# A change to a kernel

A Trainium2 kernel in Tile. Each change is traced through the code before it is run; then its result is given, and at the end why.

## The inputs

The reference program's inputs, by name, type and shape:

~~~text
x: float32 [32, 112, 256]
ctx_1024: float32 [32, 375, 256]
L0_attn_W_qkv: float32 [256, 768]
L0_attn_W_out: float32 [256, 256]
L0_xattn_Wq: float32 [256, 256]
L0_xattn_Wkv: float32 [256, 512]
L0_xattn_Wo: float32 [256, 256]
L0_xattn_rel_bias: float32 [32, 16]
L0_ffn_router_w: float32 [8, 256]
L0_ffn_gate_w: float32 [8, 256, 512]
L0_ffn_gate_b: float32 [8, 512]
L0_ffn_up_w: float32 [8, 256, 512]
L0_ffn_up_b: float32 [8, 512]
L0_ffn_down_w: float32 [8, 512, 256]
L0_ffn_down_b: float32 [8, 256]
~~~

## The kernel

This version passes the check below. Parts that the changes do not touch are left out, as marked.

~~~python
from contextlib import ExitStack
from functools import partial
import numpy as np
import concourse.bass as bass
import concourse.tile as tile
from concourse import mybir
from concourse.masks import make_identity
from concourse._compat import with_exitstack
F32 = mybir.dt.float32
I32 = mybir.dt.int32
AF = mybir.ActivationFunctionType
ALU = mybir.AluOpType
AX = mybir.AxisListType
PSUM = bass.MemoryType.PSUM
DRAM = bass.MemoryType.DRAM
B, S, D = 32, 112, 256
H, DH = 16, 16
K = 375
WINDOW = 64
NBUCKET = 32
E, FF = 8, 512
P = 128
GB = 4
NG = B // GB
GT = GB * S
KC = 125
NKC = K // KC
NC2 = D // P
NFC = FF // P
NREL = S + K - 1
MASKED = -1.0e30
FAR = 3.0e38
EPS = 1e-5
NX = 5
NWARM = 24
LAG = 4
CAP = B * S
EARLY = 6
NFIRST = 10
NPAIR = 14
NHALF = 15
NT = NPAIR + NHALF
NB = 2 * NPAIR + NHALF
TOK = B * S
ROW = D + 1 + E
NONE = E * CAP
IN_ORDER = {mybir.EngineType.PE, mybir.EngineType.DVE, mybir.EngineType.Activation}
FILLS = 28
WROW = NC2 * FF * 2 + NFC * D + 2 * NFC
def _bucket(rel):
    n = abs(rel)
    starts = (12, 16, 23, 32, 46, 64, 91)
    b = n if n < 8 else 8 + sum(n >= s for s in starts)
    return b + (16 if rel > 0 else 0)
def _one_hot_buckets():
    t = np.zeros((NBUCKET, NREL), np.float32)
    for j in range(NREL):
        t[_bucket(K - 1 - j), j] = 1.0
    return t
def _head_parity():
    odd = (np.arange(P) // DH) % 2
    return np.stack([1 - odd, odd], 1).astype(np.float32)
# ... lines 63 to 80 left out
):
    nc = tc.nc
    const = ctx.enter_context(tc.tile_pool(name="const", bufs=1))
    resid = ctx.enter_context(tc.tile_pool(name="resid", bufs=1))
    slots = ctx.enter_context(tc.tile_pool(name="slots", bufs=1, space=DRAM))
    xs = {}
    taken = resid.tile([P, E], F32, name="taken")
    xslots = slots.tile([NONE + 1, ROW], F32, name="xslots")
    def load_x(g):
        xs[g] = resid.tile([S, GB, D], F32, tag="x", name=f"x{g}", bufs=NX)
        nc.sync.dma_start(xs[g], x[g * GB:(g + 1) * GB].rearrange("b s d -> s b d"))
    load_x(0)
    ident = const.tile([P, P], F32, name="ident")
    make_identity(nc, ident)
    par = const.tile([P, 2], F32, name="par")
    nc.sync.dma_start(par, parity)
    loose = {}
    def pool_order():
        traced = nc.cur_bb.bb.instructions
        mark, before_these, these, group = traced[-1], [], [], None
        def queue():
# ... lines 102 to 106 left out
            for ins in traced[k:]:
# ... lines 108 to 113 left out
                for other in before_these:
                    tc.add_manual_dep(
# ... lines 116 to 122 left out
    keep = ctx.enter_context(tc.tile_pool(name="keep", bufs=1))
    small = ctx.enter_context(tc.tile_pool(name="small", bufs=3))
    dram = ctx.enter_context(tc.tile_pool(name="dram", bufs=1, space=DRAM))
    ps_sc = ctx.enter_context(tc.tile_pool(name="ps_sc", bufs=4, space=PSUM))
    ps_tr = ctx.enter_context(tc.tile_pool(name="ps_tr", bufs=2, space=PSUM))
    ps_pj = ctx.enter_context(tc.tile_pool(name="ps_pj", bufs=2, space=PSUM))
    def whole(name, shape, pattern, base=0, channel=0):
        i = keep.tile(shape, I32, tag="whole", name=f"{name}_i")
        nc.gpsimd.iota(i, pattern=pattern, base=base, channel_multiplier=channel)
        f = keep.tile(shape, F32, name=name)
        nc.gpsimd.tensor_copy(f, i)
        return f
    def over(v, shape, axis):
        return v.unsqueeze(axis).to_broadcast(shape)
    def row_of(ap):
        return bass.IndirectOffsetOnAxis(ap=ap, axis=0)
    with ExitStack() as att, ExitStack() as own_att:
        wpool = att.enter_context(tc.tile_pool(name="wpool", bufs=1))
        one = att.enter_context(tc.tile_pool(name="one", bufs=1))
        two = att.enter_context(tc.tile_pool(name="two", bufs=2))
        selfp = own_att.enter_context(tc.tile_pool(name="selfp", bufs=1, side="right"))
        def weight(name, ap, n, pool=wpool):
            t = pool.tile([P, NC2, n], F32, tag=name, name=name)
            nc.sync.dma_start(t, ap.rearrange("(c p) n -> p c n", p=P))
            return t
        w_qkv_sb = weight("w_qkv_sb", w_qkv, 3 * D, selfp)
        w_out_sb = weight("w_out_sb", w_out, D, selfp)
        hot = two.tile([NBUCKET, NREL], F32, tag="ct", name="hot")
        nc.sync.dma_start(hot, one_hot)
        rb = wpool.tile([NBUCKET, H], F32, name="rb")
# ... lines 153 to 156 left out
        rw_sb = keep.tile([P, NC2, 32], F32, name="rw_sb")
        db_sb = keep.tile([64, D], F32, name="db_sb")
        gates_sb = keep.tile([S, 2, 2, 32], F32, name="gates_sb")
# ... lines 160 to 166 left out
        neghalf = keep.tile([S, GB], F32, name="neghalf")
        nc.gpsimd.memset(neghalf, -0.5)
        normed = {}
        def first_norm():
            xg = xs[0]
            st = small.tile([S, GB, nc.vector.BN_STATS_DIM], F32, tag="st", name="st_first")
            mv = small.tile([S, GB, nc.vector.BN_AGGR_DIM], F32, tag="mv", name="mv_first")
            rstd = small.tile([S, GB], F32, tag="rstd", name="rstd_first")
            shift = small.tile([S, GB], F32, tag="shift", name="shift_first")
            xn = selfp.tile([S, GB, D], F32, tag="xn", name="xn_first")
            pairs = slice(0, 2), slice(2, 4)
            for two_ in pairs:
                for b in range(GB)[two_]:
                    nc.vector.bn_stats(out=st[:, b, :], in_=xg[:, b, :])
                    nc.vector.bn_aggr(out=mv[:, b, :], in_=st[:, b, :])
                nc.gpsimd.tensor_scalar(rstd[:, two_], mv[:, two_, 1], EPS, None, op0=ALU.add)
                nc.gpsimd.tensor_tensor(
                    rstd[:, two_], rstd[:, two_], neghalf[:, two_], op=ALU.pow
                )
            for two_ in pairs:
                nc.vector.scalar_tensor_tensor(
                    shift[:, two_], mv[:, two_, 0], -1.0, rstd[:, two_],
                    op0=ALU.mult, op1=ALU.mult,
                )
                even, odd = range(GB)[two_]
                nc.scalar.activation(
                    xn[:, even, :], xg[:, even, :], AF.Identity,
                    bias=shift[:, even:even + 1], scale=rstd[:, even:even + 1],
                )
                nc.vector.tensor_scalar(
                    xn[:, odd, :], xg[:, odd, :], rstd[:, odd:odd + 1], shift[:, odd:odd + 1],
                    op0=ALU.mult, op1=ALU.add,
                )
            normed[0, 1] = [xn]
        warm = ps_pj.tile([P, P], F32, tag="pj", name="warm")
        for _ in range(NWARM):
            nc.tensor.matmul(warm, ident, ident, start=True, stop=True)
        first_norm()
        wmask = selfp.tile([S, S], F32, name="wmask")
        nc.gpsimd.memset(wmask, 0.0)
        nc.gpsimd.affine_select(
            out=wmask, in_=wmask, compare_op=ALU.is_ge, fill=MASKED,
            base=0, pattern=[[-1, S]], channel_multiplier=1,
        )
        nc.gpsimd.affine_select(
            out=wmask, in_=wmask, compare_op=ALU.is_gt, fill=MASKED,
            base=WINDOW, pattern=[[1, S]], channel_multiplier=-1,
        )
        before = keep.tile([S, E, E], F32, name="before")
        nc.gpsimd.memset(before, 1.0)
        nc.gpsimd.affine_select(
            out=before, in_=before, compare_op=ALU.is_gt, fill=0.0,
            base=0, pattern=[[1, E], [-1, E]], channel_multiplier=0,
        )
        earlier = keep.tile([S, S], F32, name="earlier")
        nc.gpsimd.memset(earlier, 1.0)
        nc.gpsimd.affine_select(
            out=earlier, in_=earlier, compare_op=ALU.is_gt, fill=0.0,
            base=0, pattern=[[1, S]], channel_multiplier=-1,
        )
        ones = keep.tile([S, P], F32, name="ones")
# ... lines 228 to 230 left out
        zeros = wpool.tile([P, ROW], F32, name="zeros")
# ... lines 232 to 236 left out
        bias = wpool.tile([S, H, K], F32, name="bias")
        def spread_bias():
            vps = ps_pj.tile([P, 512], F32, tag="pj", name="vps")
            nc.tensor.matmul(vps[:H, :NREL], rb, hot, start=True, stop=True)
            by_rel = two.tile([H, NREL], F32, tag="ct", name="by_rel")
            nc.vector.tensor_copy(by_rel, vps[:H, :NREL])
            by_rel_d = dram.tile([H, NREL], F32, name="by_rel_d")
# ... lines 244 to 252 left out
        def follow(ins, others, reason):
            for other in others:
                tc.add_manual_dep(
                    ins, other.name,
                    mybir.DependencyInfo(mybir.DependencyClass.Sync, mybir.DependencyReason.DATA),
                    reason=reason,
                )
        def padded(name, rows, n, pool=wpool):
            t = pool.tile([rows, n, H, 2 * DH], F32, name=name)
            nc.gpsimd.memset(t, 0.0)
            nc.gpsimd.memset(t[:, :, :, DH:DH + 1], 1.0)
            return t
        v_self = padded("v_self", S, GB, selfp)
        outs = [one.tile([P, 2, 2, NC2, P], F32, name=f"outs{i}") for i in range(2)]
        for t in outs:
            nc.gpsimd.memset(t[:, :, :, :, S:], 1.0)
        v_cross = [padded(f"v_cross{i}", KC, NKC) for i in range(2)]
        self_in, cross_q, keys, turned, avs = {}, {}, {}, {}, {}
        def norm(g, n):
            xg = xs[g]
            st = small.tile([S, GB, nc.vector.BN_STATS_DIM], F32, tag="st", name=f"st{g}_{n}")
            mv = small.tile([S, GB, nc.vector.BN_AGGR_DIM], F32, tag="mv", name=f"mv{g}_{n}")
            rstd = small.tile([S, GB], F32, tag="rstd", name=f"rstd{g}_{n}")
            shift = small.tile([S, GB], F32, tag="shift", name=f"shift{g}_{n}")
            tag, width = ("xr", ROW) if n == 3 else ("xn", D)
            xn = (keep if n == 3 else selfp).tile([S, GB, width], F32, tag=tag, name=f"xn{g}_{n}")
            for b in range(GB):
                nc.vector.bn_stats(out=st[:, b, :], in_=xg[:, b, :])
                nc.vector.bn_aggr(out=mv[:, b, :], in_=st[:, b, :])
            nc.gpsimd.tensor_scalar(rstd, mv[:, :, 1], EPS, None, op0=ALU.add)
            nc.gpsimd.tensor_tensor(rstd, rstd, neghalf, op=ALU.pow)
            nc.gpsimd.tensor_tensor(shift, mv[:, :, 0], rstd, op=ALU.mult)
            nc.gpsimd.tensor_scalar(shift, shift, -1.0, None, op0=ALU.mult)
            normed[g, n] = xn, rstd, shift
        def scale(g, n, b2):
            xn, rstd, shift = normed[g, n][:3]
            for b in (2 * b2, 2 * b2 + 1):
                nc.scalar.activation(
                    xn[:, b, :D], xs[g][:, b, :], AF.Identity,
                    bias=shift[:, b:b + 1], scale=rstd[:, b:b + 1],
                )
            if b2 == 1:
                normed[g, n] = [xn]
        def norm_t(g, n, c):
            if c == 0:
                normed[g, n].append(keep.tile([P, NC2, GT], F32, tag="xnT", name=f"xnT{g}_{n}"))
            xn, xnT = normed[g, n]
            tp = ps_pj.tile([P, GB, S], F32, tag="pj", name=f"tp{g}_{n}_{c}")
            for b in range(GB):
                nc.tensor.transpose(tp[:, b, :], xn[:, b, c * P:(c + 1) * P], ident[:S, :S])
            nc.scalar.copy(xnT[:, c, :], tp.rearrange("p b s -> p (b s)"))
        def project(ps, w, xT):
            for k in range(NC2):
                nc.tensor.matmul(ps, w[:, k, :], xT[:, k, :], start=(k == 0), stop=(k == NC2 - 1))
        def by_parity(dst, ps):
            for p in range(2):
                nc.scalar.mul(dst[:, p, :], ps, par[:, p:p + 1])
        def self_q(g, c):
            q = selfp.tile([P, GT], F32, tag=f"q_self{c}", name=f"q_self{g}_{c}")
            ps = ps_pj.tile([P, GT], F32, tag="pj", name=f"qps{g}_{c}")
            project(ps, w_qkv_sb[:, :, c * P:(c + 1) * P], normed[g, 1][1])
            nc.scalar.mul(q, ps, DH ** -0.5)
            self_in[g, c] = [q]
        def self_k(g, c):
            k = selfp.tile([P, 2, GT], F32, tag=f"k_self{c}", name=f"k_self{g}_{c}")
            ps = ps_pj.tile([P, GT], F32, tag="pj", name=f"kps{g}_{c}")
            project(ps, w_qkv_sb[:, :, D + c * P:D + (c + 1) * P], normed[g, 1][1])
            by_parity(k, ps)
            self_in[g, c].append(k)
        def heads(v):
            return v.rearrange("q (h d) -> q h d", d=DH)
        def self_v(g, b2):
            xnT = normed[g, 1][1]
            ps = ps_pj.tile([S, 2, D], F32, tag="pj", name=f"vps{g}_{b2}")
            for i in range(2):
                b = 2 * b2 + i
                for k in range(NC2):
                    nc.tensor.matmul(
# ... lines 331 to 333 left out
            nc.scalar.copy(
                v_self[:, 2 * b2:2 * b2 + 2, :, 0:DH],
                ps.rearrange("q i (h d) -> q i h d", d=DH),
            )
        def cross_queries(g, c):
            if c == 0:
                cross_q[g] = two.tile([P, NC2, 2, GT], F32, tag="q_cross", name=f"q_cross{g}")
            ps = ps_pj.tile([P, GT], F32, tag="pj", name=f"q2ps{g}_{c}")
            project(ps, wq_sb[:, :, c * P:(c + 1) * P], normed[g, 2][1])
            by_parity(cross_q[g][:, c], ps)
        def load_context(g, b):
            ct = two.tile([P, NC2, K], F32, tag="ct", name=f"ct{g}_{b}")
            nc.sync.dma_start(ct, ctx_t[g * GB + b].rearrange("(c p) k -> p c k", p=P))
            keys[g, b] = [ct]
        def cross_k(g, b, c):
            if c == 0:
                keys[g, b].append(two.tile([P, NC2, K], F32, tag="kT", name=f"kT{g}_{b}"))
            ct, kT = keys[g, b]
            ps = ps_pj.tile([P, K], F32, tag="pj", name=f"k2ps{g}_{b}_{c}")
            project(ps, wkv_sb[:, :, c * P:(c + 1) * P], ct)
            nc.scalar.copy(kT[:, c, :], ps)
        def cross_v(g, b, js):
            ct = keys[g, b][0]
            ps = ps_pj.tile([KC, len(js), D], F32, tag="pj", name=f"v2ps{g}_{b}_{js[0]}")
# ... lines 358 to 367 left out
        def scores(cross, selfs):
            name = "_".join(str(v) for part in (cross or (), *selfs) for v in part)
            w = two.tile([S, 4, K + S], F32, tag="w", name=f"w{name}", bufs=3)
            low = small.tile([S, 3, 4], F32, tag="low", name=f"low{name}")
            at = K if cross else 0
            sc = [ps_sc.tile([S, 512], F32, tag="sc", name=f"sc{name}_{r}") for r in range(4)]
            if cross:
                g, b, s = cross
                c, p = divmod(s, 2)
                kT, q = keys[g, b][1], cross_q[g]
                for r in range(4):
                    rows = slice(32 * r, 32 * r + 32)
# ... lines 380 to 383 left out
            if selfs:
# ... lines 385 to 388 left out
                for r in range(4):
                    rows = slice(32 * r, 32 * r + 32)
                    nc.tensor.matmul(
                        sc[r][:, at:at + n * S].rearrange("q (p k) -> q p k", p=n),
                        q[rows, at_b], k[rows, p:p + n, at_b], start=True, stop=True,
                    )
            spans = []
            if cross:
                spans.append((0, K))
            spans += [(at + i * S, at + (i + 1) * S) for i in range(len(selfs))]
            for r in range(4):
                for i, (lo, hi) in enumerate(spans):
                    if cross and i == 0:
                        c, p = divmod(cross[2], 2)
                        add = bias[:, 8 * c + 2 * r + p, :]
                    else:
                        add = wmask
                    nc.vector.tensor_tensor_reduce(
                        out=w[:, r, lo:hi], in0=sc[r][:, lo:hi], in1=add,
                        scale=-1.0, scalar=FAR, op0=ALU.add, op1=ALU.min,
                        accum_out=low[:, i, r:r + 1],
                    )
            for i, (lo, hi) in enumerate(spans):
# ... lines 412 to 414 left out
                )
            return w
        def weigh(cross, selfs, j, w):
            n = NKC if cross else 0
            if j == 0:
                name = "_".join(str(v) for part in (cross or (), *selfs) for v in part)
                wT = two.tile([KC, NKC + 1, 4, S], F32, tag="wT", name=f"wT{name}", bufs=3)
                if cross:
                    turned["c", *cross] = wT, 0
                for i, part in enumerate(selfs):
                    turned["s", *part] = wT, n + i
            wT, _ = turned[("c", *cross) if cross else ("s", *selfs[0])]
            lo, m = (j * KC, KC) if j < n else (n * KC + (j - n) * S, S)
            kind = "c" if j < n else "s"
            tp = ps_tr.tile([KC, 4, S], F32, tag="tr", name=f"{kind}tr{wT.name}_{j}")
            for r in range(4):
                nc.tensor.transpose(tp[:m, r, :], w[:, r, lo:lo + m], ident[:S, :S])
            nc.scalar.activation(wT[:m, j], tp[:m], AF.Exp, scale=-1.0)
        def average(half, cross, own):
            sides = [("c", cross)] * bool(cross) + [("s", own)] * bool(own)
            av = ps_pj.tile(
# ... lines 436 to 458 left out
        def divide(cross, own):
            out_t, n = avs[cross, own], bool(cross) + bool(own)
            by_q = one.tile([P, 2, 2, 8, 2 * DH], F32, tag="by_q", name=f"by_q{len(queries)}")
# ... lines 462 to 466 left out
            tot = small.tile([P, 32], F32, tag="tot_av", name=f"tot_av{len(queries)}")
# ... lines 468 to 473 left out
        def turn(cross, own):
            out_t, by_q, n = avs[cross, own], queries[cross, own], bool(cross) + bool(own)
            for i in range(n):
                nc.vector.transpose(
                    out_t[:, i, 0].rearrange("q c k -> q (c k)"),
                    by_q[:, i, :, :, 0:DH].rearrange("q p m d -> q m p d"),
                )
        def attended(cross, own):
# ... lines 482 to 484 left out
            ps = ps_pj.tile([S, len(sides), D], F32, tag="pj", name=f"ops{name}")
# ... lines 486 to 496 left out
        def logits(g):
            xnT = normed[g, 3][1]
            ps = ps_pj.tile([P, S], F32, tag="pj", name=f"lgps{g}")
            for k in range(NC2):
                for b in range(GB):
                    nc.tensor.matmul(
                        ps[32 * b:32 * b + 32, :], rw_sb[:, k, :], xnT[:, k, b * S:(b + 1) * S],
                        start=(k == 0), stop=(k == NC2 - 1),
                    )
            lT = small.tile([P, S], F32, tag="lT", name=f"lT{g}", bufs=1)
            nc.scalar.copy(lT, ps)
            probs[g] = lT
        def choose(g):
            ps = ps_pj.tile([S, GB, 32], F32, tag="pj", name=f"lg{g}")
            nc.tensor.transpose(ps.rearrange("s b e -> s (b e)"), probs[g], ident)
            lg = ps[:, :, :E]
            top = small.tile([S, GB], F32, tag="top", name=f"top{g}")
            pr = small.tile([S, GB, E], F32, tag="pr", name=f"pr{g}")
            nc.vector.tensor_reduce(top, lg, AX.X, ALU.max)
            nc.vector.tensor_tensor(
                pr, lg, top.unsqueeze(2).to_broadcast([S, GB, E]), op=ALU.subtract
            )
            nc.scalar.activation(pr, pr, AF.Exp)
            probs[g] = [pr]
        def rank(g):
            pr = probs[g][0]
            tot = small.tile([S, GB], F32, tag="tot", name=f"tot{g}")
# ... lines 524 to 530 left out
            gt = small.tile(four, F32, tag="gt", name=f"gt{g}", bufs=1)
            eq = small.tile(four, F32, tag="eq", name=f"eq{g}", bufs=1)
# ... lines 533 to 535 left out
        def front(g):
            pr, gt, eq = probs[g]
            nc.gpsimd.tensor_tensor(
                eq, eq, before.unsqueeze(1).to_broadcast(four), op=ALU.mult
            )
            nc.gpsimd.tensor_tensor(gt, gt, eq, op=ALU.add)
        def gate(g):
            pr, gt, _ = probs.pop(g)
            rank = small.tile([S, GB, E], F32, tag="rank", name=f"rank{g}")
            nc.vector.tensor_reduce(rank, gt, AX.X, ALU.add)
            picks = small.tile([S, 2, GB, E], F32, tag="picks", name=f"picks{g}")
            nc.gpsimd.tensor_scalar(picks[:, 0], rank, 0.5, None, op0=ALU.is_lt)
            nc.gpsimd.tensor_scalar(picks[:, 1], rank, 1.5, None, op0=ALU.is_lt)
            nc.gpsimd.tensor_tensor(pr, pr, picks[:, 1], op=ALU.mult)
            picked[g] = picks
            gates_of[g] = pr
        def weight_gates(g):
            pr = gates_of[g]
            tot2 = small.tile([S, GB], F32, tag="tot", name=f"tot2{g}")
# ... lines 555 to 569 left out
        def count(g):
            count = ps_pj.tile([P, 2, GB * E], F32, tag="pj", name=f"count{g}")
# ... lines 572 to 574 left out
            row = small.tile([S, GB, E], F32, tag="row", name=f"row{g}")
# ... lines 576 to 582 left out
        def address(g):
            row, picks = rows_of[g], picked.pop(g)
            part = small.tile([S, 2, GB, E], F32, tag="part", name=f"part{g}")
            at = small.tile([S, 2, GB], F32, tag="at", name=f"at{g}")
            for k in range(2):
                nc.gpsimd.tensor_tensor(part[:, k], row, picks[:, k], op=ALU.mult)
            nc.gpsimd.tensor_tensor(part[:, 1], part[:, 1], part[:, 0], op=ALU.subtract)
            nc.vector.tensor_reduce(at, part, AX.X, ALU.add)
            to = small.tile([S, 2, GB], I32, tag="to", name=f"to{g}")
            nc.vector.tensor_copy(to, at)
            rows_of[g] = to
        def send(g, b):
            to, xn = rows_of[g], normed[g, 3][0]
            for k in range(2):
                sent = nc.gpsimd.indirect_dma_start(
                    out=xslots, out_offset=bass.IndirectOffsetOnAxis(
                        ap=to[:, k, b:b + 1], axis=0),
                    in_=xn[:, b, :], in_offset=None,
                )
                tc.declare_no_dep(sent.ins, group="sent", reason="rows differ")
                tc.add_to_no_dep_group("sent", sent.ins)
                all_sent.append(sent.ins)
                loose[sent.ins.name] = "sent"
        def blank(i, after):
            n = NONE // FILLS
            part = xslots[i * n:(i + 1) * n, :].rearrange("(p n) d -> p n d", p=P)
            filled = nc.sync.dma_start(part, zeros.unsqueeze(1).to_broadcast([P, n // P, ROW]))
            follow(filled.ins, [scored[after]], "not sooner")
        turned_gates = {}
        def turn_gates(g):
            tp = ps_pj.tile([64, 2, S], F32, tag="pj", name=f"gtp{g}")
            for i in range(2):
                nc.tensor.transpose(
                    tp[:, i, :], gates_sb[:, i].rearrange("s b e -> s (b e)"), ident[:S, :S]
                )
            gT = small.tile([64, 2, S], F32, tag="gT", name=f"gT{g}", bufs=1)
            nc.scalar.copy(gT, tp)
            turned_gates[g] = gT
        def down_bias(g):
            gT = turned_gates.pop(g)
            ps = [ps_pj.tile([S, 2, D], F32, tag="pj", name=f"dbps{g}_{b2}") for b2 in range(2)]
# ... lines 624 to 641 left out
        slot_at = keep.tile([P, NB], F32, name="slot_at")
        beyond = keep.tile([P, NB], F32, name="beyond")
        for at_blocks, n, m in ((pairs, NPAIR, 2), (singles, NHALF, 1)):
            for t, step, base in ((slot_at, m * P, 0), (beyond, 0, TOK)):
                i = keep.tile([P, n, m], I32, tag="whole", name=f"of{m}_{base}_i")
# ... lines 647 to 652 left out
        upto = keep.tile([P, E, E], F32, name="upto")
# ... lines 654 to 658 left out
        plans = {}
        def tmp(name, shape, tag=None, **kw):
            return keep.tile(shape, F32, tag=tag or name, name=f"{name}{len(plans)}", **kw)
        def marks(v, edges_, op, name):
            n = edges_.shape[-1]
            fills = tmp(f"fills_{name}", [P, E, n], "large")
            out_ = tmp(name, [P, E], bufs=2)
            nc.vector.tensor_tensor(fills, over(v, [P, E, n], 2), edges_, op=op)
            nc.vector.tensor_reduce(out_, fills, AX.X, ALU.add)
            return out_
        def lay_out(which, npair, nhalf, start, have, pairs_of, blocks_of):
# ... lines 670 to 675 left out
            def in_order(k, counts):
                sums = tmp("sums", [P, E, E])
                nc.vector.tensor_tensor(sums, over(counts, [P, E, E], 1), upto, op=ALU.mult)
                nc.vector.tensor_reduce(ends[:, k], sums, AX.X, ALU.add)
                nc.vector.tensor_tensor(begins[:, k], ends[:, k], counts, op=ALU.subtract)
# ... lines 681 to 687 left out
            if nhalf:
# ... lines 689 to 694 left out
                nc.vector.tensor_scalar(
                    behind[:, 1], behind[:, 1], float(P), None, op0=ALU.mult
                )
                yield
            own, past = tmp("own", [P, nt, E], bufs=2), tmp("past", [P, nt, E], "large")
            values = {"shift": tmp("shift_by", [P, 2, E]), "rest": tmp("rest_by", [P, 2, E])}
            for k, n, tiles_at, m in kinds:
                by = [P, n, E]
# ... lines 703 to 709 left out
                nc.vector.tensor_tensor(
                    values["shift"][:, k], start, behind[:, k], op=ALU.subtract
                )
                nc.vector.tensor_tensor(values["rest"][:, k], have, behind[:, k], op=ALU.add)
# ... lines 714 to 717 left out
            weigh_i = keep.tile([P, nt], I32, tag="weigh", name=f"weigh{which}", bufs=2)
            nc.vector.tensor_scalar(
                expert, expert, float(E - 1), float(P), op0=ALU.min, op1=ALU.mult
            )
            nc.vector.tensor_scalar(weigh_i, expert, lane[:, 0:1], None, op0=ALU.add)
            of_tile = {}
            for name in ("shift", "rest"):
                part = tmp(f"part_of_{name}", [P, nt, E], "large")
                for k, n, tiles_at, m in kinds:
                    nc.vector.tensor_tensor(
                        part[:, tiles_at], own[:, tiles_at],
                        over(values[name][:, k], [P, n, E], 1), op=ALU.mult,
                    )
                of_tile[name] = tmp(f"{name}_of", [P, nt])
# ... lines 732 to 734 left out
            there, rows = tmp("there", [P, nb]), tmp("rows", [P, nb])
            for out_, op, v in ((there, ALU.is_lt, "rest"), (rows, ALU.add, "shift")):
                for k, n, tiles_at, m in kinds:
                    at = slice(k * 2 * npair, k * 2 * npair + n * m)
                    of = slice(k * 2 * NPAIR, k * 2 * NPAIR + n * m)
                    nc.vector.tensor_tensor(
                        out_[:, at].rearrange("p (i h) -> p i h", h=m),
                        slot_at[:, of].rearrange("p (i h) -> p i h", h=m),
                        over(of_tile[v][:, tiles_at], [P, n, m], 2), op=op,
                    )
            nc.vector.scalar_tensor_tensor(
                rows, rows, float(-NONE), there, op0=ALU.add, op1=ALU.mult
            )
            rows_i = keep.tile([P, nb], I32, tag="rows_i", name=f"rows_i{which}", bufs=2)
            nc.vector.tensor_scalar(rows_i, rows, float(NONE), None, op0=ALU.add)
            aside = tmp("aside", [P, nb], bufs=2)
            nc.vector.tensor_scalar(aside, there, -1.0, 1.0, op0=ALU.mult, op1=ALU.add)
            for k, n, tiles_at, m in kinds:
                at = slice(k * 2 * npair, k * 2 * npair + n * m)
                of = slice(k * 2 * NPAIR, k * 2 * NPAIR + n * m)
                nc.vector.tensor_tensor(aside[:, at], aside[:, at], beyond[:, of], op=ALU.mult)
            plans[which] = weigh_i, rows_i, aside, own, paired
        def first_plan():
            have = tmp("have", [P, E], bufs=2)
            nc.vector.tensor_tensor(have, taken, region, op=ALU.subtract)
            full = marks(have, edges[:, :, 2::2], ALU.is_ge, "pairs_of")
            yield
            yield from lay_out(0, NFIRST, 0, region, have, full, None)
        def later_plan():
            done = plans[0][4]
            start, have = tmp("start", [P, E]), tmp("have", [P, E], bufs=2)
            nc.vector.scalar_tensor_tensor(
                start, done, float(2 * P), region, op0=ALU.mult, op1=ALU.add
            )
            nc.vector.tensor_tensor(have, taken, start, op=ALU.subtract)
            blocks_of = marks(have, edges, ALU.is_gt, "blocks_of")
            pairs_of = marks(blocks_of, evens, ALU.is_ge, "pairs_of")
            yield
            yield from lay_out(1, NPAIR, NHALF, start, have, pairs_of, blocks_of)
        order = [(0, i, 2 * i, 2) for i in range(NFIRST)]
        halves = 0
        for i in range(NPAIR):
            order.append((1, i, 2 * i, 2))
            while halves * NPAIR < (i + 1) * NHALF:
                order.append((1, NPAIR + halves, 2 * NPAIR + halves, 1))
                halves += 1
        pool_of, fetched = {}, {}
        def fetch(k):
            which, i, first, n = order[k]
            weigh_i, rows_i = plans[which][:2]
            early = k < 2
            w = pool_of["early" if early else "wts"].tile(
                [P, WROW], F32, tag="w", name=f"w{k}", bufs=2 if early else 5
            )
            nc.gpsimd.indirect_dma_start(
                out=w, out_offset=None, in_=expert_w, in_offset=row_of(weigh_i[:, i:i + 1])
            )
            xg = pool_of["early" if early else "work"].tile(
                [P, 2, ROW], F32, tag="xg", name=f"xg{k}", bufs=2 if early else 5
            )
            for h in range(n):
                got = nc.gpsimd.indirect_dma_start(
                    out=xg[:, h, :], out_offset=None, in_=xslots,
                    in_offset=row_of(rows_i[:, first + h:first + h + 1]),
                )
                follow(got.ins, all_sent[:2 * B * EARLY // NG] if which == 0 else all_sent, "rows")
            fetched[k] = w, xg
        def target(k):
            which, i, first, n = order[k]
            aside, own = plans[which][2:4]
            xg, work = fetched[k][1], pool_of["work"]
            to = work.tile([P, 2], I32, tag="to", name=f"to{k}")
            gates = work.tile([P, 2, E], F32, tag="gates", name=f"gates{k}")
            gate = work.tile([P, 2], F32, tag="gate", name=f"gate{k}")
            nc.vector.tensor_tensor(
                to[:, :n], xg[:, :n, D], aside[:, first:first + n], op=ALU.add
            )
            nc.vector.tensor_tensor(
                gates[:, :n], xg[:, :n, D + 1:], over(own[:, i], [P, n, E], 1), op=ALU.mult
            )
            nc.vector.tensor_reduce(gate[:, :n], gates[:, :n], AX.X, ALU.add)
            return to, gate
        def tiles_of(k):
            return pool_of["work" if k else "early"]
        def once(k, n=1):
            return {} if k else {"bufs": n}
        def hidden_of(k):
            return tiles_of(k).tile([P, NFC, 2 * P], F32, tag="hid", name=f"hid{k}", **once(k))
        def turned_in(k):
            n, xg = order[k][3], fetched[k][1]
            tp = ps_tr.tile([P, NC2, 2 * P], F32, tag="tr", name=f"xtp{k}")
            for c in range(NC2):
                for h in range(n):
                    nc.tensor.transpose(
                        tp[:, c, h * P:(h + 1) * P], xg[:, h, c * P:(c + 1) * P], ident
                    )
            xT = tiles_of(k).tile([P, NC2, 2 * P], F32, tag="xT", name=f"xT{k}", **once(k))
            nc.vector.tensor_copy(xT[:, :, :n * P], tp[:, :, :n * P])
            return xT
        def hidden(k, xT, hid, f):
            st, w = order[k][3] * P, fetched[k][0]
            bias_at = 2 * NC2 * FF + NFC * D
            ps = ps_sc.tile([P, 2, 2 * P], F32, tag="sc", name=f"gu{k}_{f}")
            for m in range(2):
                for c in range(NC2):
                    lo = (m * NC2 + c) * FF + f * P
                    nc.tensor.matmul(
                        ps[:, m, :st], w[:, lo:lo + P], xT[:, c, :st],
                        start=(c == 0), stop=(c == NC2 - 1),
                    )
            sil = tiles_of(k).tile([P, 2 * P], F32, tag="sil", name=f"sil{k}_{f}", **once(k, 2))
            nc.scalar.activation(
                sil[:, :st], ps[:, 0, :st], AF.Silu, bias=w[:, bias_at + f:bias_at + f + 1]
            )
            nc.vector.scalar_tensor_tensor(
                hid[:, f, :st], ps[:, 1, :st], w[:, bias_at + NFC + f:bias_at + NFC + f + 1],
                sil[:, :st], op0=ALU.add, op1=ALU.mult,
            )
        def down(k, hid, to, gate):
            n, w = order[k][3], fetched.pop(k)[0]
            py = ps_pj.tile([P, 2, D], F32, tag="pj", name=f"py{k}")
            for h in range(n):
# ... lines 857 to 862 left out
            y = pool_of["work"].tile([P, 2, D], F32, tag="y", name=f"y{k}")
            for h in range(n):
                nc.scalar.mul(y[:, h, :], py[:, h, :], gate[:, h:h + 1])
                added = nc.gpsimd.indirect_dma_start(
                    out=out, out_offset=row_of(to[:, h:h + 1]), in_=y[:, h, :], in_offset=None,
                    compute_op=ALU.add,
                )
# ... lines 870 to 874 left out
        def begin():
            begun.extend((turned_in(0), hidden_of(0)))
        def go_on(f):
            hidden(0, *begun, f)
        def experts():
            fetch(2)
            pending = None
            for k in range(len(order)):
                if k + 3 < len(order):
                    fetch(k + 3)
                if k:
                    hid = hidden_of(k)
                    for f in range(NFC):
                        hidden(k, xT, hid, f)
                        if f == 1:
                            yield
                else:
                    hid = begun[1]
                    yield
                to, gate = target(k)
                yield
                if k + 1 < len(order):
                    xT = turned_in(k + 1)
                if pending is not None:
                    down(*pending)
                pending = (k, hid, to, gate)
                if k == len(order) - 2:
                    down(*pending)
                    pending = None
            down(*pending)
        steps, averages, items = {}, {}, {}
        def put(slot, fn, *args):
            steps.setdefault(slot, []).append(partial(fn, *args))
        late = {}
        def put_late(slot, fn, *args):
            late.setdefault(slot, []).append(partial(fn, *args))
        def put_norm(norm_at, norm_t_at, g, n):
            put_late(norm_at - 1, norm, g, n)
            for c in range(NC2):
                put(norm_at + 1, scale, g, n, c)
            for c in range(NC2):
                put(norm_t_at, norm_t, g, n, c)
        def put_self_inputs(g, norm_at, norm_t_at, at, v_at):
            put_norm(norm_at, norm_t_at, g, 1)
            for c in range(NC2):
                put(at[c], self_q, g, c)
                put(at[c], self_k, g, c)
                put(v_at[c], self_v, g, c)
        def put_queries(g, norm_at, norm_t_at, q_at):
            put_norm(norm_at, norm_t_at, g, 2)
            for c in range(NC2):
                put(q_at + c, cross_queries, g, c)
        def put_route(g, norm_at, norm_t_at):
            put_norm(norm_at, norm_t_at, g, 3)
            put(norm_t_at + 1, logits, g)
            for i, fn in enumerate((choose, rank, front, gate, weight_gates, count, address)):
                put_late(norm_t_at + 1 + i, fn, g)
            for b in range(GB):
                put(norm_t_at + 8 + b, send, g, b)
            put(norm_t_at + 7, turn_gates, g)
            put_late(norm_t_at + 9, down_bias, g)
        lead = 20
        slot_of = {}
        def place(slot, kind, *parts):
            cross, selfs = items.get(slot, (None, []))
            if kind == "c":
                cross = parts[0]
            else:
                selfs = list(parts)
            items[slot] = cross, selfs
            for part in parts:
                slot_of[kind, *part] = slot
        base = {g: lead + g * 4 * GB for g in range(NG + 1)}
        for b in range(GB):
            for c in range(NC2):
                for g, first in ((0, 0), (1, 9)):
                    place(first + 2 * b + c, "s", (g, b, 2 * c), (g, b, 2 * c + 1))
            for s in range(4):
                for g in range(NG):
                    place(base[g] + 4 * b + s, "c", (g, b, s))
                for g in range(2, NG):
                    place(base[g - 2] + LAG + 4 * b + s, "s", (g, b, s))
        for half in range(2):
            for kind in "cs":
                for g in range(NG):
                    for b in range(GB):
                        slot = slot_of[kind, g, b, 2 * half + 1] + 3
                        averages.setdefault((slot, half), {})[kind] = g, b
        for (slot, half), sides in averages.items():
            if half == 1:
                both = sides.get("c"), sides.get("s")
                put_late(slot, divide, *both)
                put_late(slot + 1, turn, *both)
                put_late(slot + 2, attended, *both)
        for i in range(FILLS):
            after = divmod(i // 4, GB) + (i % 4,)
            put(slot_of["c", *after], blank, i, after)
        batches = [(g, b) for g in range(NG) for b in range(GB)]
        for i, gb in enumerate(batches):
            prior = [slot_of["c", *batches[i - 1], s] for s in range(4)] if i else [15, 16, 17, 18]
            put(slot_of["c", *batches[i - 2], 1] if i > 1 else 0, load_context, *gb)
            put(prior[1], cross_k, *gb, 0)
            put(prior[2], cross_k, *gb, 1)
            put(prior[3], cross_v, *gb, (0, 1))
            put(slot_of["c", *gb, 0], cross_v, *gb, (2,))
        for c in range(NC2):
            put(-2, norm_t, 0, 1, c)
            for fn in (self_q, self_k):
                put(c - 1, fn, 0, c)
            put(c, self_v, 0, c)
        put(-1, spread_bias)
        put_self_inputs(1, 0, 5, (7, 8), (10, 11))
        put_queries(0, 14, 17, 18)
        for g in range(NG):
            if g:
                put_route(g - 1, base[g] + 6, base[g] + 9)
            if g + 1 < NG:
                put_queries(g + 1, base[g] + 10, base[g] + 13, base[g] + 14)
            if g + 2 < NG:
                put_self_inputs(
                    g + 2, base[g] - 2, base[g] + 1, (base[g] + 2, base[g] + LAG),
                    (base[g] + 6, base[g] + 7),
                )
            if g >= NX:
                put(base[g - NX + 1] + 22, load_x, g)
        put_route(NG - 1, base[NG] + 5, base[NG] + 8)
        free_self, free_all = base[NG - 1], base[NG] + 5
        plan_at = {base[EARLY + 1] + 4: first_plan, base[NG] + 14: later_plan}
        for k in range(2):
            put(base[EARLY + 1] + 12 + k, fetch, k)
        put(base[NG] + 1, begin)
        put(base[NG] + 2, go_on, 0)
        steps[base[NG] + 3].insert(0, partial(go_on, 1))
        put(base[NG] + 3, go_on, 2)
        put_late(base[NG] + 4, go_on, 3)
        made = {}
        with tc.manual_schedule(engines=IN_ORDER):
            queue_pool = pool_order()
            def do(part):
                part()
                queue_pool()
            planning, tiles = iter(()), iter(())
            for slot in range(min(steps), max(steps) + 1):
                if slot == free_self:
                    own_att.close()
                    pool_of["early"] = ctx.enter_context(
                        tc.tile_pool(name="early", side="right", reuse_waits="tile")
                    )
                if slot == free_all:
                    att.close()
                    for name, bufs in (("wts", 5), ("work", 3)):
                        pool_of[name] = ctx.enter_context(
                            tc.tile_pool(name=name, bufs=bufs, reuse_waits="tile")
                        )
                    tiles = experts()
                if slot in plan_at:
                    planning = plan_at[slot]()
                if slot in items:
                    made[slot] = scores(*items[slot])
# ... lines 1034 to 1052 left out
                for fn in late.get(slot, []):
                    do(fn)
                next(planning, None)
                next(tiles, None)
                queue_pool()
            for _ in planning:
                next(tiles, None)
                queue_pool()
            for _ in tiles:
                queue_pool()
            queue_pool()
def kernel(**inputs):
# ... lines 1065 to 1067 left out
    def rows(w):
        n = w.shape[-1]
        return w.reshape(E, -1, P, n).transpose(0, 2, 1, 3).reshape(E * P, -1)
    expert_w = np.concatenate([
        rows(a["L0_ffn_gate_w"]), rows(a["L0_ffn_up_w"]), rows(a["L0_ffn_down_w"]),
        rows(a["L0_ffn_gate_b"][..., None]), rows(a["L0_ffn_up_b"][..., None]),
    ], 1)
    feeds = [
# ... lines 1076 to 1091 left out
    for name, v in feeds:
        v = np.ascontiguousarray(v)
        arrays[f"in_{name}_dram"] = v
        args.append(
            nc.dram_tensor(
# ... lines 1097 to 1099 left out
    args.append(nc.dram_tensor("out_0_dram", (TOK + 2 * P, D), F32, kind="ExternalOutput").ap())
# ... lines 1101 to 1105 left out
~~~

## The check

Each version is built for the chip and then run in the instruction-level simulator with its race detector on. The run must end, and the outputs must be finite and agree with the reference within bounds. A version can fail by a data race, a semaphore race, a deadlock, NaN or inf, wrong values, a read of memory that it has not written, or a refusal by the build. The simulator fills memory that was never written with NaN and refuses most reads of bytes that still belong to an earlier tile. Tile gives a tile its slot at its first write; tiles of one tag take their slots in the order in which the code first writes them, while other ready work may be reordered; a deadlock over slots is found when the kernel is built. The race detector takes semaphore waits and drains, with what follows from them, as order. Queue order serves between TensorE's matmuls and transposes, except in the row-tile case below; on another engine it does not order a compute instruction's write after an earlier compute instruction's read, whatever the distance. It also counts as data races, when nothing orders them, two engines on one PSUM bank and 32-partition quadrant, reads included; two matmuls from different row tiles of one tiling mode into one bank and quadrant; and two Pool instructions in which different Q7 cores both read or both write the same 16 partitions, the cores being counted from each operand's start partition. A wait on an engine's compute instruction covers its earlier compute instructions. Most reads of SBUF or PSUM bytes last written under another tensor's name are refused, padding included.

## Change 1, to the kernel above

~~~diff
--- before.py
+++ after.py
@@ -268,24 +268,33 @@
             nc.gpsimd.memset(t[:, :, :, :, S:], 1.0)
         v_cross = [padded(f"v_cross{i}", KC, NKC) for i in range(2)]
         self_in, cross_q, keys, turned, avs = {}, {}, {}, {}, {}
-        def norm(g, n):
+        def norm(g, n, b2):
             xg = xs[g]
-            st = small.tile([S, GB, nc.vector.BN_STATS_DIM], F32, tag="st", name=f"st{g}_{n}")
-            mv = small.tile([S, GB, nc.vector.BN_AGGR_DIM], F32, tag="mv", name=f"mv{g}_{n}")
+            if b2 == 0:
+                normed[g, n] = (
+                    small.tile([S, GB, nc.vector.BN_STATS_DIM], F32, tag="st", name=f"st{g}_{n}"),
+                    small.tile([S, GB, nc.vector.BN_AGGR_DIM], F32, tag="mv", name=f"mv{g}_{n}"),
+                )
+            st, mv = normed[g, n]
+            for b in (2 * b2, 2 * b2 + 1):
+                nc.vector.bn_stats(out=st[:, b, :], in_=xg[:, b, :])
+                nc.vector.bn_aggr(out=mv[:, b, :], in_=st[:, b, :])
+            if b2 == 0:
+                return
             rstd = small.tile([S, GB], F32, tag="rstd", name=f"rstd{g}_{n}")
             shift = small.tile([S, GB], F32, tag="shift", name=f"shift{g}_{n}")
-            tag, width = ("xr", ROW) if n == 3 else ("xn", D)
-            xn = (keep if n == 3 else selfp).tile([S, GB, width], F32, tag=tag, name=f"xn{g}_{n}")
-            for b in range(GB):
-                nc.vector.bn_stats(out=st[:, b, :], in_=xg[:, b, :])
-                nc.vector.bn_aggr(out=mv[:, b, :], in_=st[:, b, :])
             nc.gpsimd.tensor_scalar(rstd, mv[:, :, 1], EPS, None, op0=ALU.add)
             nc.gpsimd.tensor_tensor(rstd, rstd, neghalf, op=ALU.pow)
             nc.gpsimd.tensor_tensor(shift, mv[:, :, 0], rstd, op=ALU.mult)
             nc.gpsimd.tensor_scalar(shift, shift, -1.0, None, op0=ALU.mult)
-            normed[g, n] = xn, rstd, shift
+            normed[g, n] = rstd, shift
         def scale(g, n, b2):
-            xn, rstd, shift = normed[g, n][:3]
+            if b2 == 0:
+                tag, width = ("xr", ROW) if n == 3 else ("xn", D)
+                pool = keep if n == 3 else selfp
+                xn = pool.tile([S, GB, width], F32, tag=tag, name=f"xn{g}_{n}")
+                normed[g, n] = xn, *normed[g, n]
+            xn, rstd, shift = normed[g, n]
             for b in (2 * b2, 2 * b2 + 1):
                 nc.scalar.activation(
                     xn[:, b, :D], xs[g][:, b, :], AF.Identity,
@@ -304,9 +313,12 @@
         def project(ps, w, xT):
             for k in range(NC2):
                 nc.tensor.matmul(ps, w[:, k, :], xT[:, k, :], start=(k == 0), stop=(k == NC2 - 1))
-        def by_parity(dst, ps):
-            for p in range(2):
-                nc.scalar.mul(dst[:, p, :], ps, par[:, p:p + 1])
+        def by_parity(dst, ps, at_once=False):
+            nc.scalar.mul(dst[:, 0, :], ps, par[:, 0:1])
+            if at_once:
+                nc.vector.tensor_scalar(dst[:, 1, :], ps, par[:, 1:2], None, op0=ALU.mult)
+            else:
+                nc.scalar.mul(dst[:, 1, :], ps, par[:, 1:2])
         def self_q(g, c):
             q = selfp.tile([P, GT], F32, tag=f"q_self{c}", name=f"q_self{g}_{c}")
             ps = ps_pj.tile([P, GT], F32, tag="pj", name=f"qps{g}_{c}")
@@ -317,7 +329,7 @@
             k = selfp.tile([P, 2, GT], F32, tag=f"k_self{c}", name=f"k_self{g}_{c}")
             ps = ps_pj.tile([P, GT], F32, tag="pj", name=f"kps{g}_{c}")
             project(ps, w_qkv_sb[:, :, D + c * P:D + (c + 1) * P], normed[g, 1][1])
-            by_parity(k, ps)
+            by_parity(k, ps, g == 0)
             self_in[g, c].append(k)
         def heads(v):
             return v.rearrange("q (h d) -> q h d", d=DH)
@@ -340,7 +352,7 @@
                 cross_q[g] = two.tile([P, NC2, 2, GT], F32, tag="q_cross", name=f"q_cross{g}")
             ps = ps_pj.tile([P, GT], F32, tag="pj", name=f"q2ps{g}_{c}")
             project(ps, wq_sb[:, :, c * P:(c + 1) * P], normed[g, 2][1])
-            by_parity(cross_q[g][:, c], ps)
+            by_parity(cross_q[g][:, c], ps, g == 0)
         def load_context(g, b):
             ct = two.tile([P, NC2, K], F32, tag="ct", name=f"ct{g}_{b}")
             nc.sync.dma_start(ct, ctx_t[g * GB + b].rearrange("(c p) k -> p c k", p=P))
@@ -779,9 +791,9 @@
                 order.append((1, NPAIR + halves, 2 * NPAIR + halves, 1))
                 halves += 1
         pool_of, fetched = {}, {}
-        def fetch(k):
+        def fetch_weights(k):
             which, i, first, n = order[k]
-            weigh_i, rows_i = plans[which][:2]
+            weigh_i = plans[which][0]
             early = k < 2
             w = pool_of["early" if early else "wts"].tile(
                 [P, WROW], F32, tag="w", name=f"w{k}", bufs=2 if early else 5
@@ -789,6 +801,11 @@
             nc.gpsimd.indirect_dma_start(
                 out=w, out_offset=None, in_=expert_w, in_offset=row_of(weigh_i[:, i:i + 1])
             )
+            fetched[k] = [w]
+        def fetch_rows(k):
+            which, i, first, n = order[k]
+            rows_i = plans[which][1]
+            early = k < 2
             xg = pool_of["early" if early else "work"].tile(
                 [P, 2, ROW], F32, tag="xg", name=f"xg{k}", bufs=2 if early else 5
             )
@@ -798,7 +815,10 @@
                     in_offset=row_of(rows_i[:, first + h:first + h + 1]),
                 )
                 follow(got.ins, all_sent[:2 * B * EARLY // NG] if which == 0 else all_sent, "rows")
-            fetched[k] = w, xg
+            fetched[k].append(xg)
+        def fetch(k):
+            fetch_weights(k)
+            fetch_rows(k)
         def target(k):
             which, i, first, n = order[k]
             aside, own = plans[which][2:4]
@@ -908,14 +928,13 @@
         late = {}
         def put_late(slot, fn, *args):
             late.setdefault(slot, []).append(partial(fn, *args))
-        def put_norm(norm_at, norm_t_at, g, n):
-            put_late(norm_at - 1, norm, g, n)
+        def put_norm(norm_at, norm_t_at, g, n, scale_at=None):
             for c in range(NC2):
-                put(norm_at + 1, scale, g, n, c)
-            for c in range(NC2):
+                put_late(norm_at - 2 + c, norm, g, n, c)
+                put(scale_at or norm_at + 1, scale, g, n, c)
                 put(norm_t_at, norm_t, g, n, c)
-        def put_self_inputs(g, norm_at, norm_t_at, at, v_at):
-            put_norm(norm_at, norm_t_at, g, 1)
+        def put_self_inputs(g, norm_at, norm_t_at, at, v_at, scale_at=None):
+            put_norm(norm_at, norm_t_at, g, 1, scale_at)
             for c in range(NC2):
                 put(at[c], self_q, g, c)
                 put(at[c], self_k, g, c)
@@ -932,7 +951,7 @@
             for b in range(GB):
                 put(norm_t_at + 8 + b, send, g, b)
             put(norm_t_at + 7, turn_gates, g)
-            put_late(norm_t_at + 9, down_bias, g)
+            put(norm_t_at + 9, down_bias, g)
         lead = 20
         slot_of = {}
         def place(slot, kind, *parts):
@@ -981,10 +1000,11 @@
             put(-2, norm_t, 0, 1, c)
             for fn in (self_q, self_k):
                 put(c - 1, fn, 0, c)
+        for c in range(NC2):
             put(c, self_v, 0, c)
         put(-1, spread_bias)
         put_self_inputs(1, 0, 5, (7, 8), (10, 11))
-        put_queries(0, 14, 17, 18)
+        put_queries(0, 13, 17, 18)
         for g in range(NG):
             if g:
                 put_route(g - 1, base[g] + 6, base[g] + 9)
@@ -992,16 +1012,17 @@
                 put_queries(g + 1, base[g] + 10, base[g] + 13, base[g] + 14)
             if g + 2 < NG:
                 put_self_inputs(
-                    g + 2, base[g] - 2, base[g] + 1, (base[g] + 2, base[g] + LAG),
-                    (base[g] + 6, base[g] + 7),
+                    g + 2, base[g] - 2 if g else 9, base[g] + 1, (base[g] + 2, base[g] + LAG),
+                    (base[g] + 6, base[g] + 7), base[g] - 1,
                 )
             if g >= NX:
                 put(base[g - NX + 1] + 22, load_x, g)
         put_route(NG - 1, base[NG] + 5, base[NG] + 8)
         free_self, free_all = base[NG - 1], base[NG] + 5
-        plan_at = {base[EARLY + 1] + 4: first_plan, base[NG] + 14: later_plan}
+        plan_at = {base[EARLY + 1] - 1: first_plan, base[NG] + 14: later_plan}
         for k in range(2):
-            put(base[EARLY + 1] + 12 + k, fetch, k)
+            put(base[EARLY + 1] + 5 + 2 * k, fetch_weights, k)
+            put(base[EARLY + 1] + 6 + 2 * k, fetch_rows, k)
         put(base[NG] + 1, begin)
         put(base[NG] + 2, go_on, 0)
         steps[base[NG] + 3].insert(0, partial(go_on, 1))
~~~

### Trace

1. Hunks in order.
   - `norm(g, n, b2)`: half the statistics per call; `st`, `mv` pass through `normed`; rstd/shift are made at b2 == 1. The `xn` tile() moves into `scale`.
   - `by_parity(..., at_once)`: for g == 0 the second half goes to VectorE, reading a `pj` PSUM tile.
   - `fetch` splits into weights and rows; `fetched[k]` becomes a list.
   - `put_norm`: norms in late slots norm_at-2 and norm_at-1; optional `scale_at`.
   - `down_bias` moves from late to steps, same slot.
   - `self_v(0, c)` is queued after q/k.
   - Queries of group 0: norm_at 14 to 13. Group 2 self inputs: norm_at 9, scale at 19.
   - `first_plan` at base[7]-1 instead of base[7]+4; weights at +5/+7, rows at +6/+8 instead of whole fetches at +12/+13.

2. State in `normed`. b2=0 stores `(st, mv)`; b2=1 unpacks those two and stores `(rstd, shift)`; scale b2=0 stores `xn, *normed[g, n]`, three names; scale b2=1 unpacks three, then stores `[xn]`; norm_t at c=0 appends. For (1,1): norms late -2 and -1, scale at 1, norm_t at 5. The loop begins at min(steps) = -2 (`put(-2, norm_t, 0, 1, c)`), so late -2 runs. All four columns of `mv` are written before `mv[:, :, 1]` is read.

3. Does a half read x before its residual arrives? Group 0: self halves 1 sit at slots 2b+1, averages at 2b+4, `attended` late at 2b+6: 6, 8, 10, 12. `norm(0,2,0)` at 11 reads b 0,1 (6, 8). `norm(0,2,1)` at 12 reads b 2,3 (10, 12). In the late list of 12 `attended` was put by the averages loop, before `put_queries`, so it is traced first. Group 1: attended at 15+2b, last 21; norms at 28, 29. For g+1 >= 2: attended at base[g-1]+12+4b, i.e. base[g]-4, +0, +4, +8; norms at base[g]+8 (b 0,1) and +9. That holds.

4. Norm 3 of g-1: cross attended at base[g-1]+8+4b, the last at base[g]+4. The first half at base[g]+4 reads b 0,1 only; the second is at +5. For group 7: norms at base[8]+3 and +4; attended of b=3 is late at +4, again traced before the norm. In order.

5. Group 2's early norm: late 7 and 8, `norm_at` 9, reading raw xs[2], which self attention has not yet changed (its first score slot is 24). Its initial load is in omitted lines; NX=5 and `if g >= NX` leave groups 0..4 to early loads. rstd/shift then rotate through 3 buffers: first, 1_1 (slot -1), 2_1 (8), 0_2 (12), 1_2 (29). 2_1 is read at 19, and 1_2 takes another's slot. st/mv are held for one slot; no two norms overlap (base[g]+4/5, +8/9, +12/13).

6. `xn`, one buffer in selfp: xn_first read at -2; xn1_1 written 1, read 5; xn0_2 written 14, read 17; xn2_1 written 19, read 21. Had scale stayed at norm_at+1 = 10, xn2_1 would be taken before xn0_2 and read after it; `base[g] - 1` avoids that cycle. Tile gives the slot at the first write, so moving tile() changes nothing. `xr`: scale at base[g]+7, sends at +17..20, next scale at base[g+1]+7 (for group 7 at base[8]+6); columns past D are filled in omitted code through `normed[g, 3][0]`, after scale.

7. Do ScalarE and VectorE collide on `ps` in `by_parity`? `nc.scalar.mul(dst[:, 0, :], ps, ...)` and `nc.vector.tensor_scalar(dst[:, 1, :], ps, ...)` read the same bank and quadrants. On silicon read against read raises PSUM_COLLISION, as the Trainium skill's PSUM page states. But both go through one tensor, and Tile serializes any same-bank pair of two engines within a tensor. The outputs are disjoint halves in SBUF. Legality: PSUM fp32 in, a [P,1] fp32 SBUF scalar `par`, SBUF fp32 out, shapes [128, 448]; one PSUM tensor input. `par` is loaded at the start. The bank's next user waits for both readers. Values are the same product.

8. `self_v` order. Slot 0 now traces q1, k1, then v0; slot 1 traces v1. Scores at slot 0 take heads c=0 made at -1; slot 1 takes c=1 made at 0. The first average is at 3, after both v halves. xnT of group 0 is next overwritten at slot 5.

9. `down_bias` in steps at norm_t+9: `turn_gates` ran at norm_t+7 and `weight_gates` late at norm_t+5. It takes two pj tiles of a two-buffer pool; each part runs whole, so no open pj tile of another part is shown straddling it. Body partly left out. For group 7 it lands at base[8]+17, earlier within the same slot than before. x of the group is final by then; `load_x(g)` overwrites x of g-5 at base[g-4]+22, after its down_bias at base[g-4]+18.

10. Does `first_plan` see six groups? base[7]-1 = base[6]+15. Route of 5 has norm_t_at = base[6]+9; `count` is index 5, so late at base[6]+15: the same slot. `next(planning, None)` comes after the late loop, so `have = taken - region` is traced after `count(5)`. The update of `taken` is in an omitted part of count; `address` shows none. `count(6)` comes at base[7]+15, well after. With the update in count, the plan covers 0..5 exactly as before.

11. Is the plan ready for its fetches? `plans[which]` is set only at the end of `lay_out`. Nexts at -1, 0, 1, 2, 3, 4 make six before steps of +5 (formerly eight before +12). One yield is in `first_plan`; the printed one in `lay_out` is under `if nhalf`, skipped. More than four further yields in omitted lines would raise KeyError while building. The number of omitted yields is not shown; this stays an open residue.

12. Are rows present? Sends of group 5 are at base[7]+1..+4: 6·8 = 48 sends, equal to 2·32·6//8 = 48, which `follow` names. Rows are gathered at +6 and +8, after them. Group 6 sends at +17 onwards follow as writes after a read, tracked on xslots. The `early` pool opens at base[7], before +5. It reuses selfp space, whose last uses (queries of 7 at base[6]+14 and +15) precede. Early w and xg have two buffers each for k 0 and 1.

13. List form of `fetched`: users index `[k][1]`, `[k][0]`, `pop(k)[0]`, and `xg` is appended before `turned_in(0)` at base[8]+1. `fetch(k)` for k >= 2 keeps its sequence. Pool queueing in `pool_order` is partly left out; the split calls are traced forwards like other parts, so each dependency points backwards.

14. Weighing. No space grows. The riskiest access is the two-engine read of `ps` in `by_parity`, closed by Tile's same-bank serialization within a tensor; the next is the plan's `taken`, closed by late functions running before `next(planning, None)`. The remaining doubt is the count of hidden yields, a build error if too many. A pass is expected.

Verdict before the run: it passes the check (chance of passing: 86 in 100).

### Result

The version passed the check.

## Why change 1 passed

A near version deadlocked:

~~~text
DeadlockException: Deadlock detected!
Tile x5_4402 (needed by I-4403, InstDMACopy from kernel.py::91) is waiting for a slot of tag 'x' of pool 'resid' (bufs=5); all of that tag's slots are held by x0_65, x1_126, x2_128, x3_130, x4_132.
Tile ct0_2_1286 (needed by I-1287, InstDMACopy from kernel.py::358) is waiting for a slot of tag 'ct' of pool 'two' (bufs=2); all of that tag's slots are held by ct0_0_341, ct0_1_343.
Tile xn0_2_1028 (needed by I-1029, InstActivation from kernel.py::299) is waiting for a slot of tag 'xn' of pool 'selfp' (bufs=1); all of that tag's slots are held by xn2_1_820.
[cut]
~~~

From that version to this one:

~~~diff
--- before.py
+++ after.py
@@ -929,13 +929,11 @@
         def put_late(slot, fn, *args):
             late.setdefault(slot, []).append(partial(fn, *args))
-        def put_norm(norm_at, norm_t_at, g, n):
+        def put_norm(norm_at, norm_t_at, g, n, scale_at=None):
             for c in range(NC2):
                 put_late(norm_at - 2 + c, norm, g, n, c)
-            for c in range(NC2):
-                put(norm_at + 1, scale, g, n, c)
-            for c in range(NC2):
+                put(scale_at or norm_at + 1, scale, g, n, c)
                 put(norm_t_at, norm_t, g, n, c)
-        def put_self_inputs(g, norm_at, norm_t_at, at, v_at):
-            put_norm(norm_at, norm_t_at, g, 1)
+        def put_self_inputs(g, norm_at, norm_t_at, at, v_at, scale_at=None):
+            put_norm(norm_at, norm_t_at, g, 1, scale_at)
             for c in range(NC2):
                 put(at[c], self_q, g, c)
@@ -1016,5 +1014,5 @@
                 put_self_inputs(
                     g + 2, base[g] - 2 if g else 9, base[g] + 1, (base[g] + 2, base[g] + LAG),
-                    (base[g] + 6, base[g] + 7),
+                    (base[g] + 6, base[g] + 7), base[g] - 1,
                 )
             if g >= NX:
~~~

The easiest place to break is the single `xn` buffer in `selfp`. This change moves the statistics of group 2's first norm up to late slots 7 and 8 (`base[g] - 2 if g else 9`). Its `norm_t` stays at slot 21. Scaling right after the statistics would write `xn2_1` at slot 10 and hold the one buffer until slot 21. But `xn0_2` must be written at slot 14 and read at 17.

The new last argument `base[g] - 1` puts the scale at slot 19, after that read. Only the small `rstd` and `shift` tiles, three buffers each, bridge the gap. For g > 0, `base[g] - 1` equals the old `norm_at + 1`, so only group 2 moves.

The near version lacks `scale_at`. Its message says `xn0_2_1028` waits for the slot of tag `xn` (bufs=1) held by `xn2_1_820`. The release needs TensorE's transposes of slot 21. These stand behind the slot 17 transposes, which read `xn0_2`, and `IN_ORDER` keeps PE in written order. That is a cycle. The waits on `x5` and `ct0_2` are likely knock-on: both need progress past this point.

The rule comes from the code (`bufs=1`, the slot numbers, `IN_ORDER`) and from the stated rule that a slot is taken at the first write. The build found the cycle, so no program of the near version reaches a chip.

The trace in hindsight. Step 6 decided it: it lists the `xn` writes and reads (1/5, 14/17, 19/21) and derives the near version's exact cycle from a scale at slot 10. Recounting agrees. 

Step 14 names the `by_parity` read of `ps` as the riskiest access, while the near run shows the nearest fault was the `xn` slot. Step 11's open doubt is settled: with six `next` calls before base[7]+5, `lay_out` finishes in time, so its left-out lines hold at most four yields on this path. Step 9 (`down_bias`), step 10 (where `taken` is updated), step 12 (the left-out end of `pool_order`, by way of step 13) and the loads of step 5 rested on left-out lines. The pass is consistent with them but says nothing about the chip.

To carry over. When part of a stage is moved earlier in a manual schedule, list the first write and last read of every single-buffer tag it fills. Check that no other tile of that tag must be written and read in between on an in-order engine.
